# DLRM tower in raw Bass: one-hot and gathered embeddings, transposes, pairwise dots on the tensor engine, three dense layers, hand-written semaphores

A Trainium2 kernel in raw Bass, reviewed for correctness before it was run.

## The reference

~~~python
import numpy as np
import jax
import jax.numpy as jnp
def _softmax(x, axis=-1):
    return jax.nn.softmax(x, axis=axis)
def _gelu(x):
    return jax.nn.gelu(x, approximate=True)
def _silu(x):
    return jax.nn.silu(x)
def _sigmoid(x):
    return jax.nn.sigmoid(x)
def _layernorm(x, axis=-1, eps=1e-05):
    m = jnp.mean(x, axis=axis, keepdims=True)
    v = jnp.var(x, axis=axis, keepdims=True)
    return (x - m) / jnp.sqrt(v + eps)
def _scatter_add(tgt, idx, src, axis=0):
    return tgt.at[idx].add(src)
def _segment_sum(src, seg, n):
    return jax.ops.segment_sum(src, seg, n)
kernel_name = 'mk_dlrm_tower_d1_rec_r8_e07e4a'
def setup_inputs(seed: int=0):
    np.random.seed(seed)
    _w = jnp.asarray
    def _rec_inputs():
        import jax
        import jax.numpy as jnp
        _tk = jax.random.key(seed)
        dense_ctx = jax.random.normal(jax.random.fold_in(_tk, 190), (512, 16), jnp.float32)
        ids = jnp.stack([jax.random.randint(jax.random.fold_in(_tk, 200 + f), (512,), 0, v, jnp.int32) for f, v in enumerate([1250, 12500, 1250, 1250, 1000, 1000, 1000, 12500, 12500, 125000, 1000, 1250, 12500, 12500, 1000, 1250, 12500, 1250, 1000, 1250, 12500, 12500, 1000, 1000, 1000, 1250, 1250])], axis=1)
        tbl_0 = 0.05 * jax.random.normal(jax.random.fold_in(_tk, 500 + 0), (1250, 128), jnp.float32)
        tbl_1 = 0.05 * jax.random.normal(jax.random.fold_in(_tk, 500 + 1), (12500, 128), jnp.float32)
        tbl_2 = 0.05 * jax.random.normal(jax.random.fold_in(_tk, 500 + 2), (1250, 128), jnp.float32)
        tbl_3 = 0.05 * jax.random.normal(jax.random.fold_in(_tk, 500 + 3), (1250, 128), jnp.float32)
        tbl_4 = 0.05 * jax.random.normal(jax.random.fold_in(_tk, 500 + 4), (1000, 128), jnp.float32)
        tbl_5 = 0.05 * jax.random.normal(jax.random.fold_in(_tk, 500 + 5), (1000, 128), jnp.float32)
        tbl_6 = 0.05 * jax.random.normal(jax.random.fold_in(_tk, 500 + 6), (1000, 128), jnp.float32)
        tbl_7 = 0.05 * jax.random.normal(jax.random.fold_in(_tk, 500 + 7), (12500, 128), jnp.float32)
        tbl_8 = 0.05 * jax.random.normal(jax.random.fold_in(_tk, 500 + 8), (12500, 128), jnp.float32)
        tbl_9 = 0.05 * jax.random.normal(jax.random.fold_in(_tk, 500 + 9), (125000, 128), jnp.float32)
        tbl_10 = 0.05 * jax.random.normal(jax.random.fold_in(_tk, 500 + 10), (1000, 128), jnp.float32)
        tbl_11 = 0.05 * jax.random.normal(jax.random.fold_in(_tk, 500 + 11), (1250, 128), jnp.float32)
        tbl_12 = 0.05 * jax.random.normal(jax.random.fold_in(_tk, 500 + 12), (12500, 128), jnp.float32)
        tbl_13 = 0.05 * jax.random.normal(jax.random.fold_in(_tk, 500 + 13), (12500, 128), jnp.float32)
        tbl_14 = 0.05 * jax.random.normal(jax.random.fold_in(_tk, 500 + 14), (1000, 128), jnp.float32)
        tbl_15 = 0.05 * jax.random.normal(jax.random.fold_in(_tk, 500 + 15), (1250, 128), jnp.float32)
        tbl_16 = 0.05 * jax.random.normal(jax.random.fold_in(_tk, 500 + 16), (12500, 128), jnp.float32)
        tbl_17 = 0.05 * jax.random.normal(jax.random.fold_in(_tk, 500 + 17), (1250, 128), jnp.float32)
        tbl_18 = 0.05 * jax.random.normal(jax.random.fold_in(_tk, 500 + 18), (1000, 128), jnp.float32)
        tbl_19 = 0.05 * jax.random.normal(jax.random.fold_in(_tk, 500 + 19), (1250, 128), jnp.float32)
        tbl_20 = 0.05 * jax.random.normal(jax.random.fold_in(_tk, 500 + 20), (12500, 128), jnp.float32)
        tbl_21 = 0.05 * jax.random.normal(jax.random.fold_in(_tk, 500 + 21), (12500, 128), jnp.float32)
        tbl_22 = 0.05 * jax.random.normal(jax.random.fold_in(_tk, 500 + 22), (1000, 128), jnp.float32)
        tbl_23 = 0.05 * jax.random.normal(jax.random.fold_in(_tk, 500 + 23), (1000, 128), jnp.float32)
        tbl_24 = 0.05 * jax.random.normal(jax.random.fold_in(_tk, 500 + 24), (1000, 128), jnp.float32)
        tbl_25 = 0.05 * jax.random.normal(jax.random.fold_in(_tk, 500 + 25), (1250, 128), jnp.float32)
        tbl_26 = 0.05 * jax.random.normal(jax.random.fold_in(_tk, 500 + 26), (1250, 128), jnp.float32)
        _rk = jax.random.fold_in(_tk, 7)
        W_top1 = 0.0521996 * jax.random.normal(jax.random.fold_in(_tk, 801), (367, 512), jnp.float32)
        W_top2 = 0.0441942 * jax.random.normal(jax.random.fold_in(_tk, 802), (512, 256), jnp.float32)
        W_top3 = 0.0625 * jax.random.normal(jax.random.fold_in(_tk, 803), (256, 1), jnp.float32)
        b_top1 = jnp.zeros((512,), jnp.float32)
        b_top2 = jnp.zeros((256,), jnp.float32)
        return (dense_ctx, ids, tbl_0, tbl_1, tbl_2, tbl_3, tbl_4, tbl_5, tbl_6, tbl_7, tbl_8, tbl_9, tbl_10, tbl_11, tbl_12, tbl_13, tbl_14, tbl_15, tbl_16, tbl_17, tbl_18, tbl_19, tbl_20, tbl_21, tbl_22, tbl_23, tbl_24, tbl_25, tbl_26, W_top1, b_top1, W_top2, b_top2, W_top3)
    dense_ctx, ids, tbl_0, tbl_1, tbl_2, tbl_3, tbl_4, tbl_5, tbl_6, tbl_7, tbl_8, tbl_9, tbl_10, tbl_11, tbl_12, tbl_13, tbl_14, tbl_15, tbl_16, tbl_17, tbl_18, tbl_19, tbl_20, tbl_21, tbl_22, tbl_23, tbl_24, tbl_25, tbl_26, W_top1, b_top1, W_top2, b_top2, W_top3 = _rec_inputs()
    def _L0_rec_setup():
        import jax, jax.numpy as jnp
        import numpy as np
        key = jax.random.key(seed)
        B, F, D = (2048, 27, 128)
        inputs = jax.random.normal(key, (B, F, D), dtype=jnp.float32)
        return {'inputs': inputs, 'num_feas': F}
    _L0_rec_all = _L0_rec_setup()
    _L0_rec_in = {k: v for k, v in _L0_rec_all.items() if k in ()}
    del _L0_rec_all
    return {'dense_ctx': dense_ctx, 'ids': ids, 'tbl_0': tbl_0, 'tbl_1': tbl_1, 'tbl_2': tbl_2, 'tbl_3': tbl_3, 'tbl_4': tbl_4, 'tbl_5': tbl_5, 'tbl_6': tbl_6, 'tbl_7': tbl_7, 'tbl_8': tbl_8, 'tbl_9': tbl_9, 'tbl_10': tbl_10, 'tbl_11': tbl_11, 'tbl_12': tbl_12, 'tbl_13': tbl_13, 'tbl_14': tbl_14, 'tbl_15': tbl_15, 'tbl_16': tbl_16, 'tbl_17': tbl_17, 'tbl_18': tbl_18, 'tbl_19': tbl_19, 'tbl_20': tbl_20, 'tbl_21': tbl_21, 'tbl_22': tbl_22, 'tbl_23': tbl_23, 'tbl_24': tbl_24, 'tbl_25': tbl_25, 'tbl_26': tbl_26, 'W_top1': W_top1, 'b_top1': b_top1, 'W_top2': W_top2, 'b_top2': b_top2, 'W_top3': W_top3}
def reference(dense_ctx, ids, tbl_0, tbl_1, tbl_2, tbl_3, tbl_4, tbl_5, tbl_6, tbl_7, tbl_8, tbl_9, tbl_10, tbl_11, tbl_12, tbl_13, tbl_14, tbl_15, tbl_16, tbl_17, tbl_18, tbl_19, tbl_20, tbl_21, tbl_22, tbl_23, tbl_24, tbl_25, tbl_26, W_top1, b_top1, W_top2, b_top2, W_top3):
    import jax
    import jax.numpy as jnp
    def _L0_rec_ref(inputs, num_feas):
        import jax, jax.numpy as jnp
        import numpy as np
        dot_products = jnp.einsum('bnd,bmd->bnm', inputs, inputs)
        r, c = np.tril_indices(num_feas, k=-1)
        flat_interactions = dot_products[:, c, r]
        return flat_interactions
    e = jnp.stack([tbl_0[ids[:, 0]], tbl_1[ids[:, 1]], tbl_2[ids[:, 2]], tbl_3[ids[:, 3]], tbl_4[ids[:, 4]], tbl_5[ids[:, 5]], tbl_6[ids[:, 6]], tbl_7[ids[:, 7]], tbl_8[ids[:, 8]], tbl_9[ids[:, 9]], tbl_10[ids[:, 10]], tbl_11[ids[:, 11]], tbl_12[ids[:, 12]], tbl_13[ids[:, 13]], tbl_14[ids[:, 14]], tbl_15[ids[:, 15]], tbl_16[ids[:, 16]], tbl_17[ids[:, 17]], tbl_18[ids[:, 18]], tbl_19[ids[:, 19]], tbl_20[ids[:, 20]], tbl_21[ids[:, 21]], tbl_22[ids[:, 22]], tbl_23[ids[:, 23]], tbl_24[ids[:, 24]], tbl_25[ids[:, 25]], tbl_26[ids[:, 26]]], axis=1)
    z = _L0_rec_ref(e, 27)
    z = z.reshape(z.shape[0], -1)
    h = jnp.concatenate([z, dense_ctx], axis=1)
    h = jnp.maximum(h @ W_top1 + b_top1, 0.0)
    h = jnp.maximum(h @ W_top2 + b_top2, 0.0)
    y = h @ W_top3
    return y
_drawn_inputs = setup_inputs
def setup_inputs(seed=0):
    import zlib
    import numpy as np
    out = dict(_drawn_inputs(seed))
    spreads = {'b_top1': (0.0, 0.1), 'b_top2': (0.0, 0.1)}
    factors = {}
    for name, (base, spread) in spreads.items():
        noise = np.random.default_rng([zlib.crc32(name.encode()), seed]).standard_normal(out[name].shape)
        drawn = base * np.exp(spread * noise) if base else spread * noise
        out[name] = jnp.asarray(drawn.astype(out[name].dtype))
    for name, factor in factors.items():
        out[name] = (out[name] * factor).astype(out[name].dtype)
    return out
~~~

## The kernel

A first version; none has passed the check yet.

The kernel computes the whole tower for 512 samples in four tiles of 128. Six 1000-row tables are looked up by one-hot matmuls and the other 21 by indirect DMA followed by PE transposes, all landing in `embT` with 32 slots per sample. Each matmul then forms the 27x27 products of four samples, and the vector and scalar engines each copy half of the diagonal blocks into `dots`, laid out so that the first dense layer is seven accumulating matmuls. Separate semaphores order the five engines, and PSUM is split into exactly eight banks for double buffering.

~~~python
import numpy as np
import concourse.bass as bass
from concourse import mybir
from contextlib import ExitStack
B = 512
F = 27
D = 128
ND = 16
H1, H2 = 512, 256
P = 128
T = B // P
SLOT = 32
GS = P // SLOT
GROUPS = P // GS
UNIT = 8
UNITS = GROUPS // UNIT
Q = P // SLOT
K1 = 7
BANK = 512
ROWS_OH = 1000
CH = 8
CR = ROWS_OH // CH
ONEHOT = [4, 5, 6, 10, 14, 18]
X = len(ONEHOT)
NT = 4
GATHERED = [f for f in range(F) if f not in ONEHOT]
NGF = len(GATHERED)
ORDER = ONEHOT + GATHERED
TG = [(a, min(a + 4, NGF)) for a in range(0, NGF, 4)]
NTG = len(TG)
MC = H1 // P
MC2 = H2 // P
def tower(nc, ids, ids_t, dense_t, tbls, w1, w2, cols, y):
    fp32 = mybir.dt.float32
    i32 = mybir.dt.int32
    ALU = mybir.AluOpType
    ACT = mybir.ActivationFunctionType
    with ExitStack() as ctx:
        def sb(name, shape, dt=fp32):
            return ctx.enter_context(nc.sbuf_tensor(name, shape, dt))
        def pb(name, shape):
            return ctx.enter_context(nc.psum_tensor(name, shape, fp32))
        def sem(name):
            return ctx.enter_context(nc.semaphore(name))
        ids_sb = sb("ids_sb", [P, T, F], i32)
        ids_bc = sb("ids_bc", [CR, X, B], i32)
        tbl_sb = sb("tbl_sb", [CR, NT, CH * D])
        onehot = sb("onehot", [CR, 2, CH, B])
        row_i = sb("row_i", [P, CH], i32)
        row_no = sb("row_no", [P, CH])
        emb = sb("emb", [P, T, NGF, D])
        embT = sb("embT", [P, T, P, SLOT])
        ident = sb("ident", [P, P])
        dots = sb("dots", [P, T, K1, P])
        w1_sb = sb("w1_sb", [P, K1, H1])
        w2_sb = sb("w2_sb", [P, MC, H2])
        cols_sb = sb("cols_sb", [P, MC + 2 * MC2])
        b1_sb = cols_sb[:, 0:MC]
        b2_sb = cols_sb[:, MC:MC + MC2]
        w3_sb = cols_sb[:, MC + MC2:MC + 2 * MC2]
        h1 = sb("h1", [P, MC, P])
        h2 = sb("h2", [P, MC2, P])
        y_sb = sb("y_sb", [1, B])
        tp = pb("tp", [P, 2, BANK])
        gram = [pb(f"gram{i}", [P, 2, BANK]) for i in range(2)]
        ps1 = pb("ps1", [P, MC, P])
        ps2 = pb("ps2", [P, BANK])
        s_ids = sem("s_ids")
        s_idsbc = sem("s_idsbc")
        s_tbl = [sem(f"s_tbl{n}") for n in range(X)]
        s_w1 = sem("s_w1")
        s_wr = sem("s_wr")
        s_dense = sem("s_dense")
        s_rowi = sem("s_rowi")
        s_row = sem("s_row")
        s_id0 = sem("s_id0")
        s_ident = sem("s_ident")
        s_zero = sem("s_zero")
        s_oh = sem("s_oh")
        s_gat = [[sem(f"s_gat{t}_{g}") for g in range(NTG)] for t in range(T)]
        s_tp = sem("s_tp")
        s_tpfree = sem("s_tpfree")
        s_embA = sem("s_embA")
        s_gram = sem("s_gram")
        s_dots = sem("s_dots")
        s_ps1 = sem("s_ps1")
        s_h1a = sem("s_h1a")
        s_h1v = sem("s_h1v")
        s_ps2 = sem("s_ps2")
        s_h2a = sem("s_h2a")
        s_h2v = sem("s_h2v")
        s_ps3 = sem("s_ps3")
        s_y = sem("s_y")
        s_out = sem("s_out")
        block = ctx.enter_context(nc.Block())
        fills = []
        for n in range(X):
            fills.append(("oh", n))
            if n == 2:
                fills += [("tp", 0, g) for g in range(NTG)]
        for t in range(1, T):
            fills += [("tp", t, g) for g in range(NTG)]
        fill_no = {w: i for i, w in enumerate(fills)}
        @block.sync
        def _(sp):
            sp.dma_start(ids_sb[:], ids.rearrange("(t p) f -> p t f", p=P)).then_inc(s_ids, 16)
            for n, f in enumerate(ONEHOT):
                sp.dma_start(ids_bc[:, n, :], ids_t[f:f + 1, :].broadcast_to([CR, B])).then_inc(s_idsbc, 16)
            for n, f in enumerate(ONEHOT):
                if n >= NT:
                    sp.wait_ge(s_tp, fill_no[("oh", n - NT)] + 1)
                sp.dma_start(tbl_sb[:, n % NT, :], tbls[f].rearrange("(p c) d -> p (c d)", c=CH)).then_inc(s_tbl[n], 16)
            sp.wait_ge(s_y, T)
            sp.dma_start(y, y_sb[:, :]).then_inc(s_out, 16)
            sp.wait_ge(s_out, 16)
        @block.gpsimd
        def _(pool):
            nc.gpsimd.iota(row_i[:], pattern=[[1, CH]], base=0, channel_multiplier=CH).then_inc(s_rowi, 1)
            nc.gpsimd.memset(ident[:], 0.0).then_inc(s_id0, 1)
            pool.wait_ge(s_id0, 1)
            nc.gpsimd.affine_select(out=ident[:], in_=ident[:], compare_op=ALU.not_equal, fill=1.0, base=0,
                                    pattern=[[-1, P]], channel_multiplier=1).then_inc(s_ident, 1)
            pool.wait_ge(s_ids, 16)
            for t in range(T):
                for g, (a, e) in enumerate(TG):
                    for n in range(a, e):
                        f = GATHERED[n]
                        nc.gpsimd.indirect_dma_start(
                            out=emb[:, t, n, :], out_offset=None, in_=tbls[f],
                            in_offset=bass.IndirectOffsetOnAxis(ap=ids_sb[:, t, f:f + 1], axis=0),
                        ).then_inc(s_gat[t][g], 16)
        def evac_fill(eng, copy, what):
            i = fill_no[what]
            eng.wait_ge(s_tp, i + 1)
            if what[0] == "oh":
                n = what[1]
                copy(embT[:, :, :, n].rearrange("p t b -> p (t b)"), tp[:, i % 2, :]).then_inc(s_tpfree if i % 2 == 0 else s_embA, 1)
            else:
                _, t, g = what
                a, e = TG[g]
                copy(embT[:, t, :, X + a:X + e],
                     tp[:, i % 2, 0:(e - a) * P].rearrange("p (f b) -> p b f", f=e - a)).then_inc(
                         s_tpfree if i % 2 == 0 else s_embA, 1)
        def evac_unit(eng, copy, t, u, samples, final):
            i = t * UNITS + u
            eng.wait_ge(s_gram, i + 1)
            for s in samples:
                for q in range(Q):
                    nk = min(K1, F - 1 - K1 * q)
                    src = gram[i % 2][SLOT * s:SLOT * s + F, :, 0:4 * GS * F].rearrange(
                        "p h (g s j) -> p h g s j", g=4, s=GS)[:, :, :, s, K1 * q:K1 * q + nk]
                    dst = dots[SLOT * q:SLOT * q + F, t, 0:nk, :].rearrange(
                        "p k (u h g s) -> p u h g s k", u=UNITS, h=2, g=4)[:, u, :, :, s, :]
                    last = copy(dst, src)
            last.then_inc(s_dots, 1)
        @block.vector
        def _(dve):
            nc.vector.memset(dots[:], 0.0).then_inc(s_zero, 1)
            nc.vector.memset(embT[:, :, :, F:SLOT].rearrange("p t b s -> p (t b) s"), 0.0).then_inc(s_zero, 1)
            dve.wait_ge(s_rowi, 1)
            nc.vector.tensor_copy(row_no[:], row_i[:]).then_inc(s_row, 1)
            dve.wait_ge(s_row, 1)
            dve.wait_ge(s_zero, 2)
            dve.wait_ge(s_idsbc, 16 * X)
            def make_onehot(n):
                if n >= 2:
                    dve.wait_ge(s_tp, fill_no[("oh", n - 2)] + 1)
                for c in range(CH):
                    nc.vector.tensor_scalar(onehot[:, n % 2, c, :], ids_bc[:, n, :], row_no[0:CR, c:c + 1], None,
                                            ALU.is_equal).then_inc(s_oh, 1)
            made = 0
            for i, what in enumerate(fills):
                if what[0] == "oh":
                    while made < min(X, what[1] + 2):
                        make_onehot(made)
                        made += 1
                elif what[1] > 0:
                    break
                if i % 2 == 0:
                    evac_fill(dve, nc.vector.tensor_copy, what)
            for t in range(T):
                if t > 0:
                    for g in range(NTG):
                        if fill_no[("tp", t, g)] % 2 == 0:
                            evac_fill(dve, nc.vector.tensor_copy, ("tp", t, g))
                for u in range(UNITS):
                    evac_unit(dve, nc.vector.tensor_copy, t, u, (2, 3), s_dots)
                for m in range(1, MC, 2):
                    dve.wait_ge(s_ps1, t * MC + m + 1)
                    nc.vector.tensor_scalar(h1[:, m, :], ps1[:, m, :], b1_sb[:, m:m + 1], 0.0, ALU.add,
                                            ALU.max).then_inc(s_h1v, 1)
                dve.wait_ge(s_ps2, t * MC2 + 2)
                nc.vector.tensor_scalar(h2[:, 1, :], ps2[:, P:2 * P], b2_sb[:, 1:2], 0.0, ALU.add,
                                        ALU.max).then_inc(s_h2v, 1)
                dve.wait_ge(s_ps3, t + 1)
                nc.vector.tensor_copy(y_sb[:, t * P:(t + 1) * P], ps2[0:1, 2 * P:3 * P]).then_inc(s_y, 1)
        @block.scalar
        def _(act):
            act.dma_start(w1_sb[:], w1).then_inc(s_w1, 16)
            act.dma_start(w2_sb[:], w2.rearrange("(c p) n -> p c n", p=P)).then_inc(s_wr, 16)
            act.dma_start(cols_sb[:], cols).then_inc(s_wr, 16)
            act.wait_ge(s_zero, 2)
            act.dma_start(dots[3 * SLOT:3 * SLOT + ND, :, K1 - 1, :],
                          dense_t.rearrange("n (t b) -> n t b", t=T)).then_inc(s_dense, 16)
            for i, what in enumerate(fills):
                if what[0] == "tp" and what[1] > 0:
                    break
                if i % 2 == 1:
                    evac_fill(act, nc.scalar.copy, what)
            act.wait_ge(s_wr, 32)
            for t in range(T):
                if t > 0:
                    for g in range(NTG):
                        if fill_no[("tp", t, g)] % 2 == 1:
                            evac_fill(act, nc.scalar.copy, ("tp", t, g))
                for u in range(UNITS):
                    evac_unit(act, nc.scalar.copy, t, u, (0, 1), s_dots)
                for m in range(0, MC, 2):
                    act.wait_ge(s_ps1, t * MC + m + 1)
                    nc.scalar.activation(h1[:, m, :], ps1[:, m, :], ACT.Relu, bias=b1_sb[:, m:m + 1]).then_inc(s_h1a, 1)
                act.wait_ge(s_ps2, t * MC2 + 1)
                nc.scalar.activation(h2[:, 0, :], ps2[:, 0:P], ACT.Relu, bias=b2_sb[:, 0:1]).then_inc(s_h2a, 1)
        @block.tensor
        def _(pe):
            def tp_free(i):
                if i >= 2:
                    pe.wait_ge(s_tpfree if i % 2 == 0 else s_embA, i // 2)
            def one_hot(n):
                i = fill_no[("oh", n)]
                tp_free(i)
                pe.wait_ge(s_tbl[n], 16)
                for c in range(CH):
                    pe.wait_ge(s_oh, n * CH + c + 1)
                    last = nc.tensor.matmul(tp[:, i % 2, :], tbl_sb[:, n % NT, c * D:(c + 1) * D], onehot[:, n % 2, c, :],
                                            start=(c == 0), stop=(c == CH - 1))
                last.then_inc(s_tp, 1)
            def transposes(t, g):
                i = fill_no[("tp", t, g)]
                tp_free(i)
                a, e = TG[g]
                pe.wait_ge(s_gat[t][g], 16 * (e - a))
                for n in range(a, e):
                    last = nc.tensor.transpose(tp[:, i % 2, (n - a) * P:(n - a + 1) * P], emb[:, t, n, :], ident[:])
                last.then_inc(s_tp, 1)
            pe.wait_ge(s_ident, 1)
            for what in fills:
                if what[0] == "oh":
                    one_hot(what[1])
                elif what[1] == 0:
                    transposes(0, what[2])
            for t in range(T):
                if t > 0:
                    for g in range(NTG):
                        transposes(t, g)
                n_even = (fill_no[("tp", t, NTG - 1)] + 2) // 2
                n_odd = (fill_no[("tp", t, NTG - 1)] + 1) // 2
                if t == 0:
                    n_even = (fill_no[("oh", X - 1)] + 2) // 2
                    n_odd = (fill_no[("oh", X - 1)] + 1) // 2
                    pe.wait_ge(s_zero, 2)
                pe.wait_ge(s_tpfree, n_even)
                pe.wait_ge(s_embA, n_odd)
                for u in range(UNITS):
                    i = t * UNITS + u
                    if i >= 2:
                        pe.wait_ge(s_dots, 2 * (i - 1))
                    for g in range(UNIT):
                        b0 = (u * UNIT + g) * GS
                        last = nc.tensor.matmul(gram[i % 2][:, g // 4, (g % 4) * GS * F:(g % 4 + 1) * GS * F],
                                                embT[:, t, b0:b0 + GS, :].rearrange("p b s -> p (b s)"),
                                                embT[:, t, b0:b0 + GS, 0:F],
                                                start=True, stop=True)
                    last.then_inc(s_gram, 1)
                if t == 0:
                    pe.wait_ge(s_w1, 16)
                    pe.wait_ge(s_wr, 32)
                    pe.wait_ge(s_dense, 16)
                pe.wait_ge(s_dots, 2 * UNITS * (t + 1))
                for m in range(MC):
                    if t > 0 :
                        pe.wait_ge(s_h1a if m % 2 == 0 else s_h1v, 2 * (t - 1) + m // 2 + 1)
                    for k in range(K1):
                        last = nc.tensor.matmul(ps1[:, m, :], w1_sb[:, k, m * P:(m + 1) * P], dots[:, t, k, :],
                                                start=(k == 0), stop=(k == K1 - 1))
                    last.then_inc(s_ps1, 1)
                if t > 0:
                    pe.wait_ge(s_y, t)
                for m2 in range(MC2):
                    for m in range(MC):
                        pe.wait_ge(s_h1a if m % 2 == 0 else s_h1v, 2 * t + m // 2 + 1)
                        last = nc.tensor.matmul(ps2[:, m2 * P:(m2 + 1) * P], w2_sb[:, m, m2 * P:(m2 + 1) * P],
                                                h1[:, m, :], start=(m == 0), stop=(m == MC - 1))
                    last.then_inc(s_ps2, 1)
                for m2 in range(MC2):
                    pe.wait_ge(s_h2a if m2 == 0 else s_h2v, t + 1)
                    last = nc.tensor.matmul(ps2[0:1, 2 * P:3 * P], w3_sb[:, m2:m2 + 1], h2[:, m2, :],
                                            start=(m2 == 0), stop=(m2 == MC2 - 1))
                last.then_inc(s_ps3, 1)
def kernel(**inputs):
    import concourse.bacc as bacc
    from concourse.bass_utils import run_bass_kernel_spmd as run
    nc = bacc.Bacc("TRN2", target_bir_lowering=False, num_devices=1)
    arrays = {}
    def give(name, a):
        a = np.ascontiguousarray(a)
        arrays[name] = a
        return nc.dram_tensor(name, a.shape, mybir.dt.from_np(a.dtype), kind="ExternalInput").ap()
    w_top1 = np.asarray(inputs["W_top1"])
    w1 = np.zeros((P, K1, H1), w_top1.dtype)
    for j in range(F - 1):
        for i in range(j + 1, F):
            hi, lo = max(ORDER[i], ORDER[j]), min(ORDER[i], ORDER[j])
            w1[SLOT * (j // K1) + i, j % K1] = w_top1[hi * (hi - 1) // 2 + lo]
    w1[3 * SLOT:3 * SLOT + ND, K1 - 1] = w_top1[F * (F - 1) // 2:]
    ids = give("ids_dram", inputs["ids"])
    ids_t = give("ids_t_dram", np.asarray(inputs["ids"]).T)
    dense_t = give("dense_t_dram", np.asarray(inputs["dense_ctx"]).T)
    tbls = [give(f"tbl_{f}_dram", inputs[f"tbl_{f}"]) for f in range(F)]
    w1 = give("w1_dram", w1)
    w2 = give("w2_dram", inputs["W_top2"])
    columns = [np.asarray(inputs[n]).reshape(-1, P) for n in ("b_top1", "b_top2", "W_top3")]
    cols = give("cols_dram", np.concatenate(columns).T)
    y = nc.dram_tensor("y_dram", (B, 1), mybir.dt.float32, kind="ExternalOutput").ap()
    tower(nc, ids, ids_t, dense_t, tbls, w1, w2, cols, y.rearrange("b o -> o b"))
    r = run(nc, [arrays], core_ids=[0])
    return r.results[0]["y_dram"]
~~~

## The check

The check is the build for the chip, then a run in the instruction-level simulator with its race detector on. The run must end, and the outputs must be finite and agree with the reference within bounds. The ways it can end:

A. it passes
B. a data race: two accesses to the same memory (SBUF, PSUM or DRAM) that nothing orders, a PSUM bank conflict among them
C. a semaphore race: a wait that different increments can meet, or an increment or clear that is not ordered with a wait and can change what the wait sees
D. deadlock or hang: instructions wait on each other for ever, whether the build finds the cycle, the simulator stops, or the run times out
E. NaN or inf turns up in an output or on the way
F. wrong values: finite, but they differ from the reference by more than the check allows
G. a read of memory that was never written or still holds another tile's data, or an access out of bounds
H. the build refuses the kernel: no space, an operand or instruction that the hardware rules do not allow, or a check of the builder such as low-precision accumulation
I. the chip stops the program with an error

## The review, before the run

**Least trusted: `s_dots` and the reuse of `gram`.** Both the vector and the scalar engine execute `last.then_inc(s_dots, 1)` once per unit. The vector engine reads samples (2, 3) and the scalar engine samples (0, 1). Before PE overwrites `gram[i % 2]` it runs `pe.wait_ge(s_dots, 2 * (i - 1))`, which is meant to say that both engines finished units 0 to i-2.

Take t=0, i=2, where the wait is for 2. Units 0 and 1 are already issued, so `s_gram` can be 2 and neither reader waits for the other. The vector engine may add 1 for unit 0 and 1 for unit 1 while the scalar engine is still reading unit 0. The sum is 2 and PE writes `gram[0]` under that read.

In general, i increments from one engine and i-2 from the other also give 2(i-1). The same hole recurs at u=2 and u=3 of every tile. At u=0 and u=1 the previous tile's full wait already covers the value. The closing wait `2 * UNITS * (t + 1)` is sound, because it needs every increment that can exist by then. Elsewhere the code splits such pairs (`s_h1a`/`s_h1v`, `s_tpfree`/`s_embA`), but not here. The `final` argument of `evac_unit` is unused.

**Second doubt: shared banks in `ps1` and `ps2`.** `ps1` is [128, 4, 128] fp32, exactly one bank. After m=0 PE increments `s_ps1` and goes straight on to m=1, while the scalar engine reads `ps1[:, 0, :]`. This is a PE write beside a scalar read in the same bank and quadrants. The Trainium skill's PSUM page calls that a collision even at disjoint columns. `ps2` has the same pattern between its two halves and again at the final product. These come later in the run than the first `s_dots` wait.

**Checked and found safe**
- `gram` readers: the scalar engine takes partitions 0–58 and the vector engine 64–122, so their quadrants differ.
- `tp` banks: `tp_free` waits for i//2 on the semaphore of that parity. Even fills go only to the vector engine and odd fills only to the scalar engine, so the counts are exact.
- Fill counts before the products: t=0 ends at fill 11, giving 6 and 6. t=1 ends at fill 17, giving 9 and 9.
- `tbl_sb` has four slots, and loads 4 and 5 wait for one-hots 0 and 1. `onehot` has two slots, guarded through `s_tp`. `s_oh` has one incrementer, 8 per table.
- The DMA semaphores shared by several transfers (`s_idsbc` 96, `s_wr` 32, `s_gat` 16*(e-a)) are waited on only at their full totals.
- `h1` and `h2` reuse: the next tile's `s_ps1` and `s_ps2` follow the previous tile's PE reads in program order. `ps2` reuse waits on `s_y`.
- No cycle in the start-up: `make_onehot(5)` needs fill 9, whose `tp_free` needs only scalar evacuations up to fill 7, and the vector engine's own work that fills 0 to 9 need comes before `make_onehot(5)` in its order.
- Initialisation: `embT` slots 27–31 and all of `dots` are zeroed, with `s_zero` waited on by all users. Only the 432 written columns of each `gram` bank are read.
- Layout: sample b = 32u+16h+4g+s on both sides of the copy. `w1` rows 32*(j//7)+i match `dots`, and the dense rows 96–111 at k=6 are disjoint from q=3's five columns.
- The index hi(hi-1)/2+lo matches the lower-triangle order.
- Bias columns: the vector engine reaches them through PE's `s_wr` wait.
- Space: about 208,900 bytes per partition against about 212,800, and eight PSUM banks. SBUF is tight but fits.
- Numerics are fp32 throughout, and the one-hot products are exact selections.

The `s_dots` wait at the third unit is reached before the first `ps1` group, so the ambiguous semaphore should be reported first.

Chances: A 6%, B 31%, C 52%, D 2%, E 1%, F 2%, G 1%, H 4%, I 1%.

Forecast: C

## The result

The version failed with a semaphore race.

~~~text
SemaphoreRace: DVE (I-421) increments semaphore 145:s_dots from 2 to 3 and is not ordered after PE (I-966)'s wait for it >= 2, which can be met by Activation (I-626) (incremented it to 2) and also by this update: on hardware the wait may pass after either.
~~~

## The repair

A later version passed the same check. Against the failing version:

~~~diff
--- before.py
+++ after.py
@@ -63,8 +63,7 @@
         y_sb = sb("y_sb", [1, B])
         tp = pb("tp", [P, 2, BANK])
         gram = [pb(f"gram{i}", [P, 2, BANK]) for i in range(2)]
-        ps1 = pb("ps1", [P, MC, P])
-        ps2 = pb("ps2", [P, BANK])
+        half = [pb(f"half{i}", [P, 4, P]) for i in range(2)]
         s_ids = sem("s_ids")
         s_idsbc = sem("s_idsbc")
         s_tbl = [sem(f"s_tbl{n}") for n in range(X)]
@@ -82,7 +81,8 @@
         s_tpfree = sem("s_tpfree")
         s_embA = sem("s_embA")
         s_gram = sem("s_gram")
-        s_dots = sem("s_dots")
+        s_dotsa = sem("s_dotsa")
+        s_dotsv = sem("s_dotsv")
         s_ps1 = sem("s_ps1")
         s_h1a = sem("s_h1a")
         s_h1v = sem("s_h1v")
@@ -152,7 +152,7 @@
                     dst = dots[SLOT * q:SLOT * q + F, t, 0:nk, :].rearrange(
                         "p k (u h g s) -> p u h g s k", u=UNITS, h=2, g=4)[:, u, :, :, s, :]
                     last = copy(dst, src)
-            last.then_inc(s_dots, 1)
+            last.then_inc(final, 1)
         @block.vector
         def _(dve):
             nc.vector.memset(dots[:], 0.0).then_inc(s_zero, 1)
@@ -184,16 +184,16 @@
                         if fill_no[("tp", t, g)] % 2 == 0:
                             evac_fill(dve, nc.vector.tensor_copy, ("tp", t, g))
                 for u in range(UNITS):
-                    evac_unit(dve, nc.vector.tensor_copy, t, u, (2, 3), s_dots)
-                for m in range(1, MC, 2):
-                    dve.wait_ge(s_ps1, t * MC + m + 1)
-                    nc.vector.tensor_scalar(h1[:, m, :], ps1[:, m, :], b1_sb[:, m:m + 1], 0.0, ALU.add,
+                    evac_unit(dve, nc.vector.tensor_copy, t, u, (2, 3), s_dotsv)
+                dve.wait_ge(s_ps1, t * 2 + 2)
+                for m in (2, 3):
+                    nc.vector.tensor_scalar(h1[:, m, :], half[1][:, m - 2, :], b1_sb[:, m:m + 1], 0.0, ALU.add,
                                             ALU.max).then_inc(s_h1v, 1)
                 dve.wait_ge(s_ps2, t * MC2 + 2)
-                nc.vector.tensor_scalar(h2[:, 1, :], ps2[:, P:2 * P], b2_sb[:, 1:2], 0.0, ALU.add,
+                nc.vector.tensor_scalar(h2[:, 1, :], half[1][:, 2, :], b2_sb[:, 1:2], 0.0, ALU.add,
                                         ALU.max).then_inc(s_h2v, 1)
                 dve.wait_ge(s_ps3, t + 1)
-                nc.vector.tensor_copy(y_sb[:, t * P:(t + 1) * P], ps2[0:1, 2 * P:3 * P]).then_inc(s_y, 1)
+                nc.vector.tensor_copy(y_sb[:, t * P:(t + 1) * P], half[0][0:1, 3, :]).then_inc(s_y, 1)
         @block.scalar
         def _(act):
             act.dma_start(w1_sb[:], w1).then_inc(s_w1, 16)
@@ -214,12 +214,12 @@
                         if fill_no[("tp", t, g)] % 2 == 1:
                             evac_fill(act, nc.scalar.copy, ("tp", t, g))
                 for u in range(UNITS):
-                    evac_unit(act, nc.scalar.copy, t, u, (0, 1), s_dots)
-                for m in range(0, MC, 2):
-                    act.wait_ge(s_ps1, t * MC + m + 1)
-                    nc.scalar.activation(h1[:, m, :], ps1[:, m, :], ACT.Relu, bias=b1_sb[:, m:m + 1]).then_inc(s_h1a, 1)
+                    evac_unit(act, nc.scalar.copy, t, u, (0, 1), s_dotsa)
+                act.wait_ge(s_ps1, t * 2 + 1)
+                for m in (0, 1):
+                    nc.scalar.activation(h1[:, m, :], half[0][:, m, :], ACT.Relu, bias=b1_sb[:, m:m + 1]).then_inc(s_h1a, 1)
                 act.wait_ge(s_ps2, t * MC2 + 1)
-                nc.scalar.activation(h2[:, 0, :], ps2[:, 0:P], ACT.Relu, bias=b2_sb[:, 0:1]).then_inc(s_h2a, 1)
+                nc.scalar.activation(h2[:, 0, :], half[0][:, 2, :], ACT.Relu, bias=b2_sb[:, 0:1]).then_inc(s_h2a, 1)
         @block.tensor
         def _(pe):
             def tp_free(i):
@@ -263,7 +263,8 @@
                 for u in range(UNITS):
                     i = t * UNITS + u
                     if i >= 2:
-                        pe.wait_ge(s_dots, 2 * (i - 1))
+                        pe.wait_ge(s_dotsa, i - 1)
+                        pe.wait_ge(s_dotsv, i - 1)
                     for g in range(UNIT):
                         b0 = (u * UNIT + g) * GS
                         last = nc.tensor.matmul(gram[i % 2][:, g // 4, (g % 4) * GS * F:(g % 4 + 1) * GS * F],
@@ -275,25 +276,25 @@
                     pe.wait_ge(s_w1, 16)
                     pe.wait_ge(s_wr, 32)
                     pe.wait_ge(s_dense, 16)
-                pe.wait_ge(s_dots, 2 * UNITS * (t + 1))
-                for m in range(MC):
-                    if t > 0 :
-                        pe.wait_ge(s_h1a if m % 2 == 0 else s_h1v, 2 * (t - 1) + m // 2 + 1)
-                    for k in range(K1):
-                        last = nc.tensor.matmul(ps1[:, m, :], w1_sb[:, k, m * P:(m + 1) * P], dots[:, t, k, :],
-                                                start=(k == 0), stop=(k == K1 - 1))
-                    last.then_inc(s_ps1, 1)
+                pe.wait_ge(s_dotsa, UNITS * (t + 1))
+                pe.wait_ge(s_dotsv, UNITS * (t + 1))
                 if t > 0:
                     pe.wait_ge(s_y, t)
+                for m in range(MC):
+                    for k in range(K1):
+                        last = nc.tensor.matmul(half[m // 2][:, m % 2, :], w1_sb[:, k, m * P:(m + 1) * P], dots[:, t, k, :],
+                                                start=(k == 0), stop=(k == K1 - 1))
+                    if m % 2 == 1:
+                        last.then_inc(s_ps1, 1)
                 for m2 in range(MC2):
                     for m in range(MC):
-                        pe.wait_ge(s_h1a if m % 2 == 0 else s_h1v, 2 * t + m // 2 + 1)
-                        last = nc.tensor.matmul(ps2[:, m2 * P:(m2 + 1) * P], w2_sb[:, m, m2 * P:(m2 + 1) * P],
+                        pe.wait_ge(s_h1a if m < 2 else s_h1v, 2 * t + 2)
+                        last = nc.tensor.matmul(half[m2][:, 2, :], w2_sb[:, m, m2 * P:(m2 + 1) * P],
                                                 h1[:, m, :], start=(m == 0), stop=(m == MC - 1))
                     last.then_inc(s_ps2, 1)
                 for m2 in range(MC2):
                     pe.wait_ge(s_h2a if m2 == 0 else s_h2v, t + 1)
-                    last = nc.tensor.matmul(ps2[0:1, 2 * P:3 * P], w3_sb[:, m2:m2 + 1], h2[:, m2, :],
+                    last = nc.tensor.matmul(half[0][0:1, 3, :], w3_sb[:, m2:m2 + 1], h2[:, m2, :],
                                             start=(m2 == 0), stop=(m2 == MC2 - 1))
                 last.then_inc(s_ps3, 1)
 def kernel(**inputs):
~~~

## Why

**The fault.** The vector and scalar engines each end a unit in `evac_unit` with `last.then_inc(s_dots, 1)`. Both add to one semaphore. PE reads only the sum before it reuses a `gram` buffer: `pe.wait_ge(s_dots, 2 * (i - 1))`.

The wait is meant to say that each engine has finished units 0 to i-2. A sum cannot say that. By the time PE reaches the wait for unit i, it has already issued units 0 to i-1, so at the third and fourth units of a tile one reader may have added i while the other has added only i-2. That also makes 2(i-1).

**How the message comes about.** The message names a wait for `>= 2`. 2(i-1) equals 2 only at i = 2, which is t = 0, u = 2. PE has then issued units 0 and 1 into `gram[0]` and `gram[1]`. Four increments are allowed before unit 2 exists: two from each engine. Any two of them meet the wait.

In the simulated run Activation's I-626 brought the count to 2 and DVE's I-421 brought it to 3. Nothing orders DVE's increment after PE's wait. DVE's only wait in `evac_unit` is on `s_gram`, and that is satisfied by units already issued. So DVE's update could equally have been the one that let PE pass, and the tool refuses the wait.

Unit 2 writes `gram[0]`. If the second increment came from a reader's unit 1, the other reader may still be in unit 0, reading `gram[0]`.

**What the repair does.** It declares `s_dotsa` and `s_dotsv`, passes one to each caller of `evac_unit`, and changes the last line to `last.then_inc(final, 1)`. PE now runs `pe.wait_ge(s_dotsa, i - 1)` and `pe.wait_ge(s_dotsv, i - 1)`. Each semaphore has one incrementer that works through the units in order, so the value i-1 can only mean that this engine finished units 0 to i-2. This is a cure: it orders the overwrite after both readers, besides satisfying the checker.

The tile-end wait becomes `UNITS * (t + 1)` on each semaphore. The old `2 * UNITS * (t + 1)` needed every increment that could exist by then, so it was not ambiguous. It changes only because the name is gone.

**What is unrelated to this message.** The replacement of `ps1` and `ps2` by `half`, the single `s_ps1` increment per pair of blocks, the grouping of `m` into (0, 1) and (2, 3), the changed `s_h1a`/`s_h1v` counts and the earlier `s_y` wait do not touch `s_dots`. They keep PE from writing a bank that the scalar or vector engine is reading. In the failing version PE could write `ps1[:, 1, :]` while the scalar engine read `ps1[:, 0, :]`, all in one bank.

**Not settled.** The message does not show who made the increment from 0 to 1. If DVE did, the observed order was the intended one. If Activation did, PE's wait was met before DVE finished unit 0. No run with `s_dots` alone split is shown, so whether the shared banks would have been the next failure is not shown. The passing run covers both changes together.

## On a chip

Yes, harm is possible: PE's matmuls write all 128 partitions of a `gram` buffer that a lagging reader may still be reading, so `dots` could receive another unit's products. By the Trainium skill's PSUM page, such an overlap in one bank and quadrant also raises a collision error and returns wrong data to the reader. This rests on the code, that page and the tool's words "on hardware the wait may pass after either"; how often one reader falls a whole unit behind is not shown.

## The review in hindsight

The forecast was right, and the deciding step was asking what else can make the sum. The review took t=0, i=2, saw that units 0 and 1 were already issued, and counted that one engine's two increments meet the wait for 2 alone. That is the very wait the tool names.

It also ranked this wait ahead of the shared `ps1` bank, because PE reaches the third unit before the first dense layer, and the tool's one report is of this wait. It cleared the tile-end wait for the correct reason: that wait needs every increment possible by then.

The concern over `ps1` and `ps2` is neither confirmed nor refuted by the failing run, although the repair rebuilt those banks too. No real flaw in the review shows.

## What to carry to other kernels

When two engines increment one semaphore and a third waits for a sum, list every increment that can occur before the wait, not only the intended ones. If more can occur than the wait needs, and nothing else orders them, the sum does not say who has finished. Double buffering makes this possible, because a fast reader may already be working in the second buffer. Give each engine its own semaphore and wait on each; where a shared sum stays and nothing else orders its increments, check that the wait needs every increment possible at that point.
